# Row-by-row fetch path on the sync queue: its cadence, lead, ring and semaphore counts, together with the order of work in the closing pairs

A Trainium2 kernel in Tile, reviewed for correctness before it was run.

## The reference

~~~python
import numpy as np
import jax
import jax.numpy as jnp
def _softmax(x, axis=-1):
    return jax.nn.softmax(x, axis=axis)
def _gelu(x):
    return jax.nn.gelu(x, approximate=True)
def _silu(x):
    return jax.nn.silu(x)
def _sigmoid(x):
    return jax.nn.sigmoid(x)
def _layernorm(x, axis=-1, eps=1e-5):
    m = jnp.mean(x, axis=axis, keepdims=True)
    v = jnp.var(x, axis=axis, keepdims=True)
    return (x - m) / jnp.sqrt(v + eps)
def _scatter_add(tgt, idx, src, axis=0):
    return tgt.at[idx].add(src)
def _segment_sum(src, seg, n):
    return jax.ops.segment_sum(src, seg, n)
kernel_name = 'mk_rec_standalone_d1_rec_7086f9'
def setup_inputs(seed: int = 0):
    np.random.seed(seed)
    _w = jnp.asarray
    def _rec_inputs():
        import jax
        import jax.numpy as jnp
        _rk = jax.random.key(seed)
        r_batch_user = jnp.stack([jax.random.randint(jax.random.fold_in(jax.random.fold_in(_rk, 1), 0), (16384,), 18, 99999, jnp.int32), jax.random.randint(jax.random.fold_in(jax.random.fold_in(_rk, 1), 1), (16384,), 0, 99995, jnp.int32), jax.random.randint(jax.random.fold_in(jax.random.fold_in(_rk, 1), 2), (16384,), 0, 99985, jnp.int32), jax.random.randint(jax.random.fold_in(jax.random.fold_in(_rk, 1), 3), (16384,), 4, 99995, jnp.int32), jax.random.randint(jax.random.fold_in(jax.random.fold_in(_rk, 1), 4), (16384,), 6, 99990, jnp.int32), jax.random.randint(jax.random.fold_in(jax.random.fold_in(_rk, 1), 5), (16384,), 6, 100000, jnp.int32), jax.random.randint(jax.random.fold_in(jax.random.fold_in(_rk, 1), 6), (16384,), 12, 99990, jnp.int32), jax.random.randint(jax.random.fold_in(jax.random.fold_in(_rk, 1), 7), (16384,), 2, 99999, jnp.int32), jax.random.randint(jax.random.fold_in(jax.random.fold_in(_rk, 1), 8), (16384,), 1, 99986, jnp.int32), jax.random.randint(jax.random.fold_in(jax.random.fold_in(_rk, 1), 9), (16384,), 14, 99993, jnp.int32), jax.random.randint(jax.random.fold_in(jax.random.fold_in(_rk, 1), 10), (16384,), 13, 99999, jnp.int32), jax.random.randint(jax.random.fold_in(jax.random.fold_in(_rk, 1), 11), (16384,), 5, 99957, jnp.int32), jax.random.randint(jax.random.fold_in(jax.random.fold_in(_rk, 1), 12), (16384,), 1, 100001, jnp.int32), jax.random.randint(jax.random.fold_in(jax.random.fold_in(_rk, 1), 13), (16384,), 12, 99995, jnp.int32), jax.random.randint(jax.random.fold_in(jax.random.fold_in(_rk, 1), 14), (16384,), 13, 100001, jnp.int32), jax.random.randint(jax.random.fold_in(jax.random.fold_in(_rk, 1), 15), (16384,), 30, 99998, jnp.int32), jax.random.randint(jax.random.fold_in(jax.random.fold_in(_rk, 1), 16), (16384,), 18, 100001, jnp.int32), jax.random.randint(jax.random.fold_in(jax.random.fold_in(_rk, 1), 17), (16384,), 12, 100000, jnp.int32), jax.random.randint(jax.random.fold_in(jax.random.fold_in(_rk, 1), 18), (16384,), 1, 99997, jnp.int32), jax.random.randint(jax.random.fold_in(jax.random.fold_in(_rk, 1), 19), (16384,), 8, 100001, jnp.int32), jax.random.randint(jax.random.fold_in(jax.random.fold_in(_rk, 1), 20), (16384,), 12, 100000, jnp.int32), jax.random.randint(jax.random.fold_in(jax.random.fold_in(_rk, 1), 21), (16384,), 37, 99995, jnp.int32), jax.random.randint(jax.random.fold_in(jax.random.fold_in(_rk, 1), 22), (16384,), 7, 99989, jnp.int32), jax.random.randint(jax.random.fold_in(jax.random.fold_in(_rk, 1), 23), (16384,), 0, 100000, jnp.int32), jax.random.randint(jax.random.fold_in(jax.random.fold_in(_rk, 1), 24), (16384,), 9, 99998, jnp.int32), jax.random.randint(jax.random.fold_in(jax.random.fold_in(_rk, 1), 25), (16384,), 6, 99989, jnp.int32), jax.random.randint(jax.random.fold_in(jax.random.fold_in(_rk, 1), 26), (16384,), 5, 99998, jnp.int32), jax.random.randint(jax.random.fold_in(jax.random.fold_in(_rk, 1), 27), (16384,), 5, 99996, jnp.int32), jax.random.randint(jax.random.fold_in(jax.random.fold_in(_rk, 1), 28), (16384,), 6, 99984, jnp.int32), jax.random.randint(jax.random.fold_in(jax.random.fold_in(_rk, 1), 29), (16384,), 19, 99963, jnp.int32), jax.random.randint(jax.random.fold_in(jax.random.fold_in(_rk, 1), 30), (16384,), 3, 99967, jnp.int32), jax.random.randint(jax.random.fold_in(jax.random.fold_in(_rk, 1), 31), (16384,), 44, 99980, jnp.int32), jax.random.randint(jax.random.fold_in(jax.random.fold_in(_rk, 1), 32), (16384,), 6, 99998, jnp.int32), jax.random.randint(jax.random.fold_in(jax.random.fold_in(_rk, 1), 33), (16384,), 29, 99988, jnp.int32), jax.random.randint(jax.random.fold_in(jax.random.fold_in(_rk, 1), 34), (16384,), 52, 99996, jnp.int32), jax.random.randint(jax.random.fold_in(jax.random.fold_in(_rk, 1), 35), (16384,), 27, 100001, jnp.int32), jax.random.randint(jax.random.fold_in(jax.random.fold_in(_rk, 1), 36), (16384,), 0, 99997, jnp.int32), jax.random.randint(jax.random.fold_in(jax.random.fold_in(_rk, 1), 37), (16384,), 7, 99980, jnp.int32), jax.random.randint(jax.random.fold_in(jax.random.fold_in(_rk, 1), 38), (16384,), 9, 99998, jnp.int32), jax.random.randint(jax.random.fold_in(jax.random.fold_in(_rk, 1), 39), (16384,), 21, 99998, jnp.int32), jax.random.randint(jax.random.fold_in(jax.random.fold_in(_rk, 1), 40), (16384,), 0, 99994, jnp.int32), jax.random.randint(jax.random.fold_in(jax.random.fold_in(_rk, 1), 41), (16384,), 3, 99997, jnp.int32), jax.random.randint(jax.random.fold_in(jax.random.fold_in(_rk, 1), 42), (16384,), 8, 99991, jnp.int32), jax.random.randint(jax.random.fold_in(jax.random.fold_in(_rk, 1), 43), (16384,), 19, 99987, jnp.int32), jax.random.randint(jax.random.fold_in(jax.random.fold_in(_rk, 1), 44), (16384,), 20, 99994, jnp.int32), jax.random.randint(jax.random.fold_in(jax.random.fold_in(_rk, 1), 45), (16384,), 22, 99981, jnp.int32), jax.random.randint(jax.random.fold_in(jax.random.fold_in(_rk, 1), 46), (16384,), 12, 99991, jnp.int32), jax.random.randint(jax.random.fold_in(jax.random.fold_in(_rk, 1), 47), (16384,), 4, 99984, jnp.int32), jax.random.randint(jax.random.fold_in(jax.random.fold_in(_rk, 1), 48), (16384,), 20, 99995, jnp.int32), jax.random.randint(jax.random.fold_in(jax.random.fold_in(_rk, 1), 49), (16384,), 22, 100001, jnp.int32), jax.random.randint(jax.random.fold_in(jax.random.fold_in(_rk, 1), 50), (16384,), 2, 99996, jnp.int32), jax.random.randint(jax.random.fold_in(jax.random.fold_in(_rk, 1), 51), (16384,), 14, 99985, jnp.int32), jax.random.randint(jax.random.fold_in(jax.random.fold_in(_rk, 1), 52), (16384,), 4, 99996, jnp.int32), jax.random.randint(jax.random.fold_in(jax.random.fold_in(_rk, 1), 53), (16384,), 9, 99978, jnp.int32), jax.random.randint(jax.random.fold_in(jax.random.fold_in(_rk, 1), 54), (16384,), 7, 99994, jnp.int32), jax.random.randint(jax.random.fold_in(jax.random.fold_in(_rk, 1), 55), (16384,), 20, 99984, jnp.int32), jax.random.randint(jax.random.fold_in(jax.random.fold_in(_rk, 1), 56), (16384,), 23, 99994, jnp.int32), jax.random.randint(jax.random.fold_in(jax.random.fold_in(_rk, 1), 57), (16384,), 6, 99993, jnp.int32), jax.random.randint(jax.random.fold_in(jax.random.fold_in(_rk, 1), 58), (16384,), 22, 99991, jnp.int32), jax.random.randint(jax.random.fold_in(jax.random.fold_in(_rk, 1), 59), (16384,), 3, 99995, jnp.int32), jax.random.randint(jax.random.fold_in(jax.random.fold_in(_rk, 1), 60), (16384,), 9, 99988, jnp.int32), jax.random.randint(jax.random.fold_in(jax.random.fold_in(_rk, 1), 61), (16384,), 4, 99991, jnp.int32), jax.random.randint(jax.random.fold_in(jax.random.fold_in(_rk, 1), 62), (16384,), 13, 99992, jnp.int32), jax.random.randint(jax.random.fold_in(jax.random.fold_in(_rk, 1), 63), (16384,), 17, 99981, jnp.int32), jax.random.randint(jax.random.fold_in(jax.random.fold_in(_rk, 1), 64), (16384,), 5, 99997, jnp.int32), jax.random.randint(jax.random.fold_in(jax.random.fold_in(_rk, 1), 65), (16384,), 12, 99990, jnp.int32), jax.random.randint(jax.random.fold_in(jax.random.fold_in(_rk, 1), 66), (16384,), 46, 99984, jnp.int32), jax.random.randint(jax.random.fold_in(jax.random.fold_in(_rk, 1), 67), (16384,), 9, 99960, jnp.int32), jax.random.randint(jax.random.fold_in(jax.random.fold_in(_rk, 1), 68), (16384,), 26, 99988, jnp.int32)], axis=1)
        r_batch_label = jax.random.randint(jax.random.fold_in(_rk, 2), (16384, 1), 1, 99989, jnp.int32)
        return r_batch_user, r_batch_label
    r_batch_user, r_batch_label = _rec_inputs()
    def _L0_rec_setup():
        import jax, jax.numpy as jnp
        import numpy as np
        ITEM_NUM = 100000
        E = 96
        FG = [20, 20, 10, 10, 2, 2, 2, 1, 1, 1]
        F = sum(FG)
        G = len(FG)
        B = 8192
        EPS_DICE = 1e-09
        EPS_BN = 1e-05
        def _bn_eval(x, eps):
            return x * (1.0 / np.sqrt(1.0 + eps))
        def _dice(x, alpha, eps):
            p = jax.nn.sigmoid(_bn_eval(x, eps))
            return (alpha * (1.0 - p) + p) * x
        def _forward(batch_user, batch_label, emb, W1, b1, a1, W2, b2, W3, b3, Wf1, bf1, af1, Wf2, bf2, af2, Wf3, bf3, window):
            u = emb[batch_user]
            ql = emb[batch_label[:, 0]]
            q = jnp.broadcast_to(ql[:, None, :], u.shape)
            z = jnp.concatenate([q, u, q - u, q * u], axis=-1)
            h = _dice(z @ W1 + b1, a1, EPS_DICE)
            h = h @ W2 + b2
            att = h @ W3 + b3
            eff = (batch_user < ITEM_NUM)[..., None]
            pre = jnp.where(eff, u * att, 0.0)
            pooled = jnp.einsum('gf,bfe->bge', window, pre).reshape(u.shape[0], G * E)
            x = jnp.concatenate([pooled, ql], axis=-1)
            h = _dice(_bn_eval(x @ Wf1 + bf1, EPS_BN), af1, EPS_DICE)
            h = _dice(_bn_eval(h @ Wf2 + bf2, EPS_BN), af2, EPS_DICE)
            return h @ Wf3 + bf3
        key = jax.random.key(seed)
        k = jax.random.split(key, 16)
        def xav(kk, shape):
            return jax.random.normal(kk, shape, jnp.float32) * np.sqrt(2.0 / (shape[0] + shape[1]))
        emb = jax.random.normal(k[0], (ITEM_NUM + 1, E), jnp.float32) * 0.0001
        W1 = xav(k[1], (4 * E, 64))
        b1 = jnp.zeros((64,), jnp.float32)
        a1 = jax.random.uniform(k[2], (64,), jnp.float32)
        W2 = xav(k[3], (64, 16))
        b2 = jnp.zeros((16,), jnp.float32)
        W3 = xav(k[4], (16, 1))
        b3 = jnp.zeros((1,), jnp.float32)
        Wf1 = xav(k[5], ((G + 1) * E, 200))
        bf1 = jnp.zeros((200,), jnp.float32)
        af1 = jax.random.uniform(k[6], (200,), jnp.float32)
        Wf2 = xav(k[7], (200, 80))
        bf2 = jnp.zeros((80,), jnp.float32)
        af2 = jax.random.uniform(k[8], (80,), jnp.float32)
        Wf3 = xav(k[9], (80, 1))
        bf3 = jnp.zeros((1,), jnp.float32)
        wm = np.zeros((G, F), np.float32)
        s = 0
        for i, f in enumerate(FG):
            wm[i, s:s + f] = 1.0
            s += f
        window = jnp.asarray(wm)
        batch_user = jax.random.randint(k[10], (B, F), 0, ITEM_NUM + 1)
        batch_label = jax.random.randint(k[11], (B, 1), 0, ITEM_NUM)
        return dict(batch_user=batch_user, batch_label=batch_label, emb=emb, W1=W1, b1=b1, a1=a1, W2=W2, b2=b2, W3=W3, b3=b3, Wf1=Wf1, bf1=bf1, af1=af1, Wf2=Wf2, bf2=bf2, af2=af2, Wf3=Wf3, bf3=bf3, window=window)
    _L0_rec_all = _L0_rec_setup()
    _L0_rec_in = {k: v for k, v in _L0_rec_all.items() if k in ('emb', 'W1', 'b1', 'a1', 'W2', 'b2', 'W3', 'b3', 'Wf1', 'bf1', 'af1', 'Wf2', 'bf2', 'af2', 'Wf3', 'bf3', 'window', )}
    del _L0_rec_all
    return {
        "r_batch_user": r_batch_user,
        "r_batch_label": r_batch_label,
        "L0_rec_emb": _L0_rec_in["emb"],
        "L0_rec_W1": _L0_rec_in["W1"],
        "L0_rec_b1": _L0_rec_in["b1"],
        "L0_rec_a1": _L0_rec_in["a1"],
        "L0_rec_W2": _L0_rec_in["W2"],
        "L0_rec_b2": _L0_rec_in["b2"],
        "L0_rec_W3": _L0_rec_in["W3"],
        "L0_rec_b3": _L0_rec_in["b3"],
        "L0_rec_Wf1": _L0_rec_in["Wf1"],
        "L0_rec_bf1": _L0_rec_in["bf1"],
        "L0_rec_af1": _L0_rec_in["af1"],
        "L0_rec_Wf2": _L0_rec_in["Wf2"],
        "L0_rec_bf2": _L0_rec_in["bf2"],
        "L0_rec_af2": _L0_rec_in["af2"],
        "L0_rec_Wf3": _L0_rec_in["Wf3"],
        "L0_rec_bf3": _L0_rec_in["bf3"],
        "L0_rec_window": _L0_rec_in["window"],
    }
def reference(r_batch_user, r_batch_label, L0_rec_emb, L0_rec_W1, L0_rec_b1, L0_rec_a1, L0_rec_W2, L0_rec_b2, L0_rec_W3, L0_rec_b3, L0_rec_Wf1, L0_rec_bf1, L0_rec_af1, L0_rec_Wf2, L0_rec_bf2, L0_rec_af2, L0_rec_Wf3, L0_rec_bf3, L0_rec_window):
    import jax
    import jax.numpy as jnp
    def _L0_rec_ref(batch_user, batch_label, emb, W1, b1, a1, W2, b2, W3, b3, Wf1, bf1, af1, Wf2, bf2, af2, Wf3, bf3, window):
        import jax, jax.numpy as jnp
        import numpy as np
        ITEM_NUM = 100000
        E = 96
        FG = [20, 20, 10, 10, 2, 2, 2, 1, 1, 1]
        F = sum(FG)
        G = len(FG)
        B = 8192
        EPS_DICE = 1e-09
        EPS_BN = 1e-05
        def _bn_eval(x, eps):
            return x * (1.0 / np.sqrt(1.0 + eps))
        def _dice(x, alpha, eps):
            p = jax.nn.sigmoid(_bn_eval(x, eps))
            return (alpha * (1.0 - p) + p) * x
        def _forward(batch_user, batch_label, emb, W1, b1, a1, W2, b2, W3, b3, Wf1, bf1, af1, Wf2, bf2, af2, Wf3, bf3, window):
            u = emb[batch_user]
            ql = emb[batch_label[:, 0]]
            q = jnp.broadcast_to(ql[:, None, :], u.shape)
            z = jnp.concatenate([q, u, q - u, q * u], axis=-1)
            h = _dice(z @ W1 + b1, a1, EPS_DICE)
            h = h @ W2 + b2
            att = h @ W3 + b3
            eff = (batch_user < ITEM_NUM)[..., None]
            pre = jnp.where(eff, u * att, 0.0)
            pooled = jnp.einsum('gf,bfe->bge', window, pre).reshape(u.shape[0], G * E)
            x = jnp.concatenate([pooled, ql], axis=-1)
            h = _dice(_bn_eval(x @ Wf1 + bf1, EPS_BN), af1, EPS_DICE)
            h = _dice(_bn_eval(h @ Wf2 + bf2, EPS_BN), af2, EPS_DICE)
            return h @ Wf3 + bf3
        return _forward(batch_user, batch_label, emb, W1, b1, a1, W2, b2, W3, b3, Wf1, bf1, af1, Wf2, bf2, af2, Wf3, bf3, window)
    y = _L0_rec_ref(r_batch_user, r_batch_label, L0_rec_emb, L0_rec_W1, L0_rec_b1, L0_rec_a1, L0_rec_W2, L0_rec_b2, L0_rec_W3, L0_rec_b3, L0_rec_Wf1, L0_rec_bf1, L0_rec_af1, L0_rec_Wf2, L0_rec_bf2, L0_rec_af2, L0_rec_Wf3, L0_rec_bf3, L0_rec_window)
    return y
~~~

## The kernel before

This version passed the check below.

~~~python
from contextlib import ExitStack
import numpy as np
import concourse.bass as bass
import concourse.tile as tile
from concourse import mybir
from concourse._compat import with_exitstack
from concourse.masks import make_identity
F32 = mybir.dt.float32
I32 = mybir.dt.int32
U8 = mybir.dt.uint8
AF = mybir.ActivationFunctionType
ALU = mybir.AluOpType
PSUM = bass.MemoryType.PSUM
P = 128
B, F, E, G = 16384, 69, 96, 10
ITEM_NUM = 100000
H1, H2 = 64, 16
D1, D2 = 200, 80
DH = D1 // 2
BLK = 512
NBLK = B // BLK
NQ = BLK // P
NT = F * NQ
NCOL = NT + NQ
NPAIR = NBLK * F // 2
S_DICE = float(1.0 / np.sqrt(1.0 + 1e-9))
S_BN = float(1.0 / np.sqrt(1.0 + 1e-5))
NIDS = 4
NUT, NQUT = 8, 6
CLOSE = 9
HALVES = slice(0, BLK // 2), slice(BLK // 2, BLK)
NV = 4
PER_BANK = 512 // F
ROW_BYTES = 4 * E
SLOT = 3
SP_STEPS = 17
SP_FIRST = 8
SP_AHEAD = 24
SP_CHUNKS = [2 * (int(SP_STEPS * s) + SP_FIRST) + 1 for s in range(64)]
SP_RING = 4
ACT_ROWS = 8
ACT_FIRST = 4
ACT_GROUP = 3
ACT_AHEAD = 5
ACT_CHUNKS = [2 * ((s + 1) * P // ACT_ROWS + ACT_AHEAD) for s in range(0)]
ACT_RING = 4
SINGLES = SP_CHUNKS + ACT_CHUNKS
NSB = (len(SINGLES) + P - 1) // P
NSEM = 4
RING_BYTES = 4096
def chunk_of(c):
    return divmod(c, F)
class Pack:
    def __init__(self, **shapes):
        self.places, self.width = {}, 0
        for name, (row, n, m) in shapes.items():
            self.places[name] = slice(row, row + n), slice(self.width, self.width + m)
            self.width += m
    def of(self, tile, name):
        p, c = self.places[name]
        return tile[p, c]
    def fill(self, **values):
        t = np.zeros((P, self.width), np.float32)
        for name, v in values.items():
            p, c = self.places[name]
            t[p, c] = v
        return t
NEAR = Pack(
    W1=(0, E, 4 * H1),
    b1=(E, 1, H1),
    a1=(0, P, 1),
    W2T=(0, H2, 2 * H1),
    W3=(0, H2, 1),
    b2=(0, H2, 1),
    b3=(0, P, 1),
)
FAR = Pack(
    Wq=(0, E, D1),
    Wf2=(0, DH, 2 * D2),
    Wf3=(0, D2, 1),
    bf1=(0, DH, 2),
    af1=(0, DH, 2),
    bf2=(0, D2, 1),
    af2=(0, D2, 1),
    bf3=(0, P, 1),
)
FIELDS = Pack(
    Wg=(0, P, D1 // NV * E),
    window=(0, P, F),
)
@with_exitstack
def rec_kernel(
    ctx: ExitStack,
    tc: tile.TileContext,
    idx0: bass.AP,
    idx: bass.AP,
    emb: bass.AP,
    rows: bass.AP,
    single_rows: bass.AP,
    near: bass.AP,
    far: bass.AP,
    fields: bass.AP,
    out: bass.AP,
    ring: bass.AP,
):
    nc = tc.nc
    row_bytes = rows.bitcast(U8).rearrange("(o n) k -> o (n k)", o=1)
    const = ctx.enter_context(tc.tile_pool(name="const", bufs=1))
    ipool = ctx.enter_context(tc.tile_pool(name="ipool", bufs=2))
    upool = ctx.enter_context(tc.tile_pool(name="upool", bufs=19))
    ypool = ctx.enter_context(tc.tile_pool(name="ypool", bufs=3))
    ppool = ctx.enter_context(tc.tile_pool(name="ppool", bufs=6))
    bpool = ctx.enter_context(tc.tile_pool(name="bpool", bufs=2))
    xpool = ctx.enter_context(tc.tile_pool(name="xpool", bufs=1))
    ids = {0: const.tile([P, NCOL], I32, name="ids0")}
    nc.sync.dma_start(out=ids[0], in_=idx0)
    def load_ids(n):
        t = ipool.tile([P, NIDS, NCOL], I32, tag="ids", name=f"ids{n}")
        nc.sync.dma_start(out=t.rearrange("p b n -> p (b n)"), in_=idx[(n - 1) // NIDS])
        for k in range(NIDS):
            ids[n + k] = t[:, k, :]
    offsets = const.tile([P, NSB, P], I32, name="offsets")
    nc.sync.dma_start(out=offsets.rearrange("p b r -> p (b r)"), in_=single_rows)
    nc.vector.tensor_scalar(offsets, offsets, 3, None, ALU.mult)
    nc.vector.tensor_scalar(offsets, offsets, 7, None, ALU.logical_shift_left)
    wn = const.tile([P, NEAR.width], F32, name="wn")
    nc.sync.dma_start(out=wn, in_=near)
    wf = const.tile([P, FAR.width], F32, name="wf")
    nc.sync.dma_start(out=wf, in_=far)
    wv = const.tile([P, FIELDS.width], F32, name="wv")
    nc.sync.dma_start(out=wv, in_=fields)
    ident = const.tile([P, P], F32, name="ident")
    make_identity(nc, ident)
    w1 = NEAR.of(wn, "W1").rearrange("e (k h) -> e k h", h=H1)
    Cq = const.tile([E + 1, H1], F32, name="Cq")
    nc.vector.tensor_add(Cq[0:E, :], w1[:, 0, :], w1[:, 2, :])
    nc.vector.tensor_copy(Cq[E : E + 1], NEAR.of(wn, "b1"))
    AW = const.tile([P, H1], F32, name="AW")
    nc.vector.memset(AW[E:P, :], 0.0)
    nc.vector.tensor_copy(AW[E:P, 0 : H1 // 2], ident[E:P, E:P])
    nc.vector.tensor_sub(AW[0:E], w1[:, 1, :], w1[:, 2, :])
    BW = const.tile([P, H1], F32, name="BW")
    nc.vector.memset(BW[E:P, :], 0.0)
    nc.vector.tensor_copy(BW[E:P, H1 // 2 : H1], ident[E:P, E:P])
    nc.vector.tensor_copy(BW[0:E], w1[:, 3, :])
    uTs = [const.tile([P, BLK], F32, name=f"uT{i}") for i in range(NUT)]
    quTs = [const.tile([P, BLK], F32, name=f"quT{i}") for i in range(NQUT)]
    cT = const.tile([P, 2, BLK], F32, name="cT")
    qTs = []
    for i in range(2):
        t = const.tile([E + 1, BLK], F32, name=f"qT{i}")
        nc.vector.memset(t[E : E + 1, :], 1.0)
        qTs.append(t)
    a1c = NEAR.of(wn, "a1")
    na1c = const.tile([P, 1], F32, name="na1c")
    nc.vector.tensor_scalar(na1c, a1c, -1.0, 1.0, ALU.mult, ALU.add)
    w3 = NEAR.of(wn, "W3")
    w3b = const.tile([H2, E], F32, name="w3b")
    nc.vector.tensor_copy(w3b, w3.to_broadcast([H2, E]))
    b2m = const.tile([H2, P], F32, name="b2m")
    nc.vector.tensor_copy(b2m, NEAR.of(wn, "b2").to_broadcast([H2, P]))
    vrep = const.tile([P, E], F32, name="vrep")
    bb = const.tile([P, 1], F32, name="bb")
    wq = FAR.of(wf, "Wq")
    wf2 = FAR.of(wf, "Wf2").rearrange("e (k n) -> e k n", n=D2)
    wf3 = FAR.of(wf, "Wf3")
    bf1c = [FAR.of(wf, "bf1")[:, i : i + 1] for i in range(2)]
    af1c = [FAR.of(wf, "af1")[:, i : i + 1] for i in range(2)]
    bf2c = FAR.of(wf, "bf2")
    af2c = FAR.of(wf, "af2")
    bf3c = FAR.of(wf, "bf3")
    res = const.tile([P, NBLK * NQ], F32, name="res")
    def dice_weights(b, a, name):
        sb, sa, sna = (const.tile(list(b.shape), F32, name=f"{name}_{k}") for k in range(3))
        nc.vector.tensor_scalar_mul(sb, b, S_BN * S_DICE)
        nc.vector.tensor_scalar_mul(sa, a, S_BN)
        nc.vector.tensor_scalar(sna, a, -S_BN, S_BN, ALU.mult, ALU.add)
        return sb, sa, sna
    dice1 = [dice_weights(b, a, f"dice1_{i}") for i, (b, a) in enumerate(zip(bf1c, af1c))]
    dice2 = dice_weights(bf2c, af2c, "dice2")
    with tc.tile_pool(name="prep_ps", bufs=1, space=PSUM) as pps:
        pv = pps.tile([P, E], F32, name="pv")
        nc.tensor.matmul(pv, NEAR.of(wn, "W2T"), w3b, start=True, stop=True)
        nc.vector.tensor_copy(vrep, pv)
        pb = pps.tile([P, 1], F32, name="pb")
        nc.tensor.matmul(pb, b2m, w3, start=True, stop=True)
        nc.vector.tensor_add(bb, pb, NEAR.of(wn, "b3"))
    ps_tr = ctx.enter_context(tc.tile_pool(name="ps_tr", bufs=2, space=PSUM))
    ps_h = ctx.enter_context(tc.tile_pool(name="ps_h", bufs=2, space=PSUM))
    ps_x = ctx.enter_context(tc.tile_pool(name="ps_x", bufs=2, space=PSUM))
    ps_p = ctx.enter_context(tc.tile_pool(name="ps_p", bufs=1, space=PSUM))
    V = const.tile([E, F, D1], F32, name="V")
    wg = FIELDS.of(wv, "Wg").rearrange("p (n e) -> p n e", e=E)
    window = FIELDS.of(wv, "window")
    def field_weights(k):
        x, q = divmod(k, NV)
        x0, x1 = x * PER_BANK, min((x + 1) * PER_BANK, D1 // NV)
        pv = ps_x.tile([E, PER_BANK, F], F32, tag="x", name=f"pV{k}")[:, 0 : x1 - x0, :]
        at = slice(32 * q, 32 * q + G)
        for x in range(x0, x1):
            nc.tensor.matmul(pv[:, x - x0, :], wg[at, x, :], window[at], start=True, stop=True)
        copy = nc.scalar.copy if k % 2 else nc.vector.tensor_copy
        n = q * (D1 // NV)
        copy(V[:, :, n + x0 : n + x1], pv.rearrange("e n f -> e f n"))
    def gather(table, dst, index):
        nc.gpsimd.indirect_dma_start(
            out=dst,
            out_offset=None,
            in_=table,
            in_offset=bass.IndirectOffsetOnAxis(ap=index, axis=0),
        )
    def call(f, *args):
        return lambda: f(*args)
    places = {}
    class Singles:
        def __init__(self, name, engine, kind, chunks, first, buffers, group):
            self.name, self.engine, self.kind, self.group = name, engine, kind, group
            self.chunks, self.first, self.buffers = chunks, first, buffers
            self.sems = [tc.alloc_semaphore(f"{name}{k}") for k in range(NSEM)]
            self.given = [0] * NSEM
        def load(self, s, start):
            i, stop = self.first + s, min(P, start + self.group)
            _, values = nc.values_load_multi_w_load_instructions(
                offsets[i % P : i % P + 1, i // P, start:stop],
                engines=[self.kind],
                min_val=0,
                max_val=ITEM_NUM * ROW_BYTES,
                skip_runtime_bounds_check_because="offsets of rows of the table",
            )
            self.values = dict(enumerate(values, start))
        def fetch(self, s, start, stop):
            b, k = self.buffers[s % len(self.buffers)], s % NSEM
            for r in range(start, stop):
                if r % self.group == 0:
                    self.load(s, r)
                d = self.engine.dma_start(
                    out=ring[r : r + 1, b], in_=row_bytes[:, bass.ds(self.values[r], ROW_BYTES)]
                ).then_inc(self.sems[k], 16)
                tc.no_tile_sem_insts.add(d.ins.name)
                tc.declare_no_dep(d.ins, group=f"ring{b}", reason="a buffer's readers have waited for its rows")
                fresh.setdefault(b, []).append(d.ins)
            if stop == P:
                for ins in fresh.pop(b):
                    tc.add_to_no_dep_group(f"ring{b}", ins)
                self.given[k] += 16 * P
                places[self.chunks[s]] = b, self.sems[k], self.given[k]
    fresh = {}
    def single(c, t):
        return places.get(c) if t == SLOT else None
    def wait_for_single(c, t):
        if single(c, t):
            nc.tensor.wait_ge(*single(c, t)[1:])
    def read_rows(op, out, u, c, t, other, **how):
        at = single(c, t)
        ins = op(out, ring[:, at[0]].bitcast(F32) if at else u[:, 4 * (c % 2) + t, :], other, **how)
        if at:
            tc.declare_no_dep(ins.ins, group=f"ring{at[0]}", reason="waited for by semaphore")
    def head_gather(n):
        q = bpool.tile([P, NQ, E], F32, tag="q", name=f"q{n}")
        for k in range(NQ):
            gather(emb, q[:, k, :], ids[n][:, NT + k : NT + k + 1])
        return q
    def head_turn(n, q):
        pq = ps_x.tile([E, BLK], F32, tag="x", name=f"pq{n}")
        for k in range(NQ):
            nc.tensor.transpose(pq[:, k * P : (k + 1) * P], q[:, k, :], ident)
        nc.vector.tensor_copy(qTs[n % 2][0:E, 0:BLK], pq)
    def head_rows(n):
        for h in range(2):
            pc = ps_x.tile([P, BLK], F32, tag="x", name=f"pc{n}_{h}")
            nc.tensor.matmul(
                pc[E:P, :], Cq[:, h * H1 // 2 : (h + 1) * H1 // 2], qTs[n % 2], start=True, stop=True
            )
            nc.vector.tensor_copy(cT[E:P, h, :], pc[E:P])
    def label_rows(c):
        k = c % F
        places = [(uTs, NUT), (quTs, NQUT)]
        return [
            lambda t=t, h=h, m=m: nc.scalar.copy(t[c % m][E:P, :], cT[E:P, h, :])
            for h, (t, m) in enumerate(places)
            if k < m
        ]
    def fetch(i, between={}):
        u = upool.tile([P, 8, E], F32, tag="u", name=f"u{i}")
        for j in range(2):
            c = 2 * i + j
            n, k = chunk_of(c)
            ptr = ps_tr.tile([E, BLK], F32, tag="tr", name=f"ptr{c}")
            for t in range(NQ):
                for work in between.get((j, t), ()):
                    work()
                if single(c, t):
                    wait_for_single(c, t)
                else:
                    gather(rows, u[:, 4 * j + t, :], ids[n][:, 4 * k + t : 4 * k + t + 1])
                read_rows(nc.tensor.transpose, ptr[:, t * P : (t + 1) * P], u, c, t, ident)
            nc.vector.tensor_copy(uTs[c % NUT][0:E], ptr)
            nc.vector.tensor_tensor(quTs[c % NQUT][0:E], ptr, qTs[n % 2][0:E], ALU.mult)
    def hidden(i):
        ph = ps_h.tile([P, BLK], F32, tag="h", name=f"ph{i}")
        sums = [(2 * i + j, ph[j * H1 : (j + 1) * H1, :]) for j in range(2)]
        for c, p in sums:
            nc.tensor.matmul(p, AW, uTs[c % NUT], start=True, stop=False)
        for c, p in sums:
            nc.tensor.matmul(p, BW, quTs[c % NQUT], start=False, stop=True)
        y = ypool.tile([P, BLK], F32, tag="y", name=f"y{i}")
        nc.scalar.activation(y, ph, AF.Sigmoid, scale=S_DICE)
        phs[i], ys[i] = ph, y
    def gate(i):
        nc.scalar.activation(ys[i], ys[i], AF.Identity, bias=a1c, scale=na1c)
        nc.vector.tensor_mul(ys[i], phs.pop(i), ys[i])
    def attend(c):
        i, j = divmod(c, 2)
        pa = ps_x.tile([E, BLK], F32, tag="x", name=f"pa{c}")
        at = slice(j * H1, (j + 1) * H1)
        nc.tensor.matmul(pa, vrep[at], ys[i][at], start=True, stop=True)
        pres[c] = ppool.tile([E, BLK], F32, tag="pre", name=f"pre{c}")
        nc.vector.scalar_tensor_tensor(pres[c], pa, bb[0:E], uTs[c % NUT][0:E], ALU.add, ALU.mult)
    def top1(c):
        n, k = chunk_of(c)
        if k == 0:
            p1s[n] = [ps_p.tile([DH, BLK], F32, tag=f"p{h}", name=f"p1_{n}_{h}") for h in range(2)]
            for h, p in enumerate(p1s[n]):
                nc.tensor.matmul(p, wq[:, h * DH : (h + 1) * DH], qTs[n % 2][0:E], start=True, stop=False)
        pre = pres.pop(c)
        for h, p in enumerate(p1s[n]):
            nc.tensor.matmul(p, V[:, k, h * DH : (h + 1) * DH], pre, start=False, stop=(k == F - 1))
    def top1_last(n):
        for s in HALVES:
            for k in (F - 2, F - 1):
                for h, p in enumerate(p1s[n]):
                    weights = V[:, k, h * DH : (h + 1) * DH]
                    nc.tensor.matmul(p[:, s], weights, pres[n * F + k][:, s], start=False, stop=(k == F - 1 and s is HALVES[1]))
    def top1_gates(n):
        x1s[n] = xpool.tile([DH, 2, BLK], F32, tag="x1", name=f"x1_{n}")
        gs = [xpool.tile([DH, BLK], F32, tag=f"g{h}", name=f"g1_{n}_{h}") for h in range(2)]
        def first(h):
            nc.scalar.activation(gs[h], p1s[n][h], AF.Sigmoid, bias=dice1[h][0], scale=S_BN * S_DICE)
        def second(h):
            _, sa, sna = dice1[h]
            nc.scalar.activation(gs[h], gs[h], AF.Identity, bias=sa, scale=sna)
            nc.vector.scalar_tensor_tensor(x1s[n][:, h, :], p1s[n][h], bf1c[h], gs[h], ALU.add, ALU.mult)
        return [call(f, h) for f in (first, second) for h in range(2)]
    def top2(n):
        x2 = xpool.tile([D2, BLK], F32, tag="x2", name=f"x2_{n}")
        g2 = xpool.tile([DH, BLK], F32, tag="g0", name=f"g2_{n}")[0:D2]
        p2 = ps_x.tile([D2, BLK], F32, tag="x", name=f"p2_{n}")
        for i in range(2):
            nc.tensor.matmul(p2, wf2[:, i, :], x1s[n][:, i, :], start=(i == 0), stop=(i == 1))
        x2s[n] = x2
        sb, sa, sna = dice2
        def first():
            nc.scalar.activation(g2, p2, AF.Sigmoid, bias=sb, scale=S_BN * S_DICE)
        def second():
            nc.scalar.activation(g2, g2, AF.Identity, bias=sa, scale=sna)
            nc.vector.scalar_tensor_tensor(x2, p2, bf2c, g2, ALU.add, ALU.mult)
        return [first, second]
    def top3(n):
        x2 = x2s.pop(n)
        p3 = ps_x.tile([P, NQ], F32, tag="x", name=f"p3_{n}")
        for k in range(NQ):
            nc.tensor.matmul(p3[:, k : k + 1], x2[:, k * P : (k + 1) * P], wf3, start=True, stop=True)
        nc.vector.tensor_scalar(res[:, n * NQ : (n + 1) * NQ], p3, bf3c, None, ALU.add)
    def store(n0, n1):
        p4 = ps_x.tile([n1 - n0, P], F32, tag="x", name=f"p4_{n0}")
        nc.tensor.transpose(p4, res[:, n0:n1], ident)
        r = ypool.tile([P, BLK], F32, tag="y", name=f"r{n0}")[0 : n1 - n0, 0:P]
        nc.vector.tensor_copy(r, p4)
        nc.sync.dma_start(out=out[n0 * P : n1 * P].rearrange("(m p) o -> m (p o)", p=P), in_=r)
    def finish():
        n = NBLK - 1
        x1 = xpool.tile([DH, 2, BLK], F32, tag="x1", name="x1_last")
        g1 = [xpool.tile([DH, BLK], F32, tag=f"g{h}", name=f"g1_last_{h}") for h in range(2)]
        x2 = xpool.tile([D2, BLK], F32, tag="x2", name="x2_last")
        g2 = ypool.tile([P, BLK], F32, tag="y", name="g2_last")[0:D2]
        r = ypool.tile([P, BLK], F32, tag="y", name="r_last")[0:1]
        p2 = [ps_x.tile([D2, BLK // 2], F32, tag="x", name=f"p2_last_{k}") for k in range(2)]
        p3 = [ps_h.tile([1, BLK // 2], F32, tag="h", name=f"p3_last_{k}") for k in range(2)]
        sb, sa, sna = dice2
        for s in HALVES:
            for h in range(2):
                nc.scalar.activation(
                    g1[h][:, s], p1s[n][h][:, s], AF.Sigmoid, bias=dice1[h][0], scale=S_BN * S_DICE
                )
            nc.scalar.activation(g1[0][:, s], g1[0][:, s], AF.Identity, bias=dice1[0][1], scale=dice1[0][2])
            nc.vector.tensor_scalar(g1[1][:, s], g1[1][:, s], dice1[1][2], dice1[1][1], ALU.mult, ALU.add)
            for h in (1, 0):
                nc.vector.scalar_tensor_tensor(
                    x1[:, h, s], p1s[n][h][:, s], bf1c[h], g1[h][:, s], ALU.add, ALU.mult
                )
        for s, p in zip(HALVES, p2):
            for h in (1, 0):
                nc.tensor.matmul(p, wf2[:, h, :], x1[:, h, s], start=(h == 1), stop=(h == 0))
            nc.scalar.activation(g2[:, s], p, AF.Sigmoid, bias=sb, scale=S_BN * S_DICE)
            nc.vector.tensor_scalar(g2[:, s], g2[:, s], sna, sa, ALU.mult, ALU.add)
            nc.vector.scalar_tensor_tensor(x2[:, s], p, bf2c, g2[:, s], ALU.add, ALU.mult)
        for s, p in zip(HALVES, p3):
            nc.tensor.matmul(p, wf3, x2[:, s], start=True, stop=True)
            nc.vector.tensor_scalar(r[:, s], p, bf3c[0:1], None, ALU.add)
        nc.sync.dma_start(out=out[n * BLK :].rearrange("p o -> o p"), in_=r)
    pres, p1s, x1s, x2s, qs, phs, ys = ({} for _ in range(7))
    plan = {}
    def at(step, *work):
        plan.setdefault(step, []).extend(work)
    by_sync = Singles("sp", nc.sync, mybir.EngineType.SP, SP_CHUNKS, 0, range(SP_RING), 32)
    for s, m in enumerate(SP_CHUNKS):
        at(max(0, m // 2 - SP_AHEAD), lambda s=s: by_sync.fetch(s, 0, P))
    by_scalar = Singles(
        "act",
        nc.scalar,
        mybir.EngineType.Activation,
        ACT_CHUNKS,
        len(SP_CHUNKS),
        range(SP_RING, SP_RING + ACT_RING),
        32,
    )
    def scalar_rows(i, first, last):
        row, stop = (min(i * ACT_ROWS + n, len(ACT_CHUNKS) * P) for n in (first, last))
        while row < stop:
            s, start = divmod(row, P)
            n = min(P - start, stop - row)
            by_scalar.fetch(s, start, start + n)
            row += n
    c = NPAIR - CLOSE
    last = NPAIR - 1
    gates, tops2, tops3 = {}, {}, {}
    late = []
    def tops(step, chunks):
        for m in chunks:
            at(step, call(top1, m))
            n, k = chunk_of(m)
            if k == F - 1:
                gates[step], tops2[step + 1], tops3[step + 2] = n, n, n
    def busy(i):
        jobs = []
        if i in gates:
            jobs += top1_gates(gates[i])
        if i in tops2:
            jobs += top2(tops2[i])
        if i in tops3:
            top3(tops3[i])
        for m in (2 * i - 2, 2 * i - 1):
            if m >= F:
                jobs += label_rows(m)
        rows = [(r, min(r + ACT_GROUP, ACT_ROWS)) for r in range(ACT_FIRST if i >= 2 else 0, ACT_ROWS, ACT_GROUP)]
        while rows or jobs:
            if rows and i < c:
                scalar_rows(i, *rows.pop(0))
            else:
                rows = []
            if jobs:
                jobs.pop(0)()
    for i in range(c):
        if i >= 2:
            at(i, call(hidden, i - 2), call(scalar_rows, i, 0, ACT_FIRST))
        if i >= 3:
            at(i, call(attend, 2 * i - 6), call(attend, 2 * i - 5))
        if i >= 2:
            at(i, call(gate, i - 2))
        if i >= 4:
            due = late + [2 * i - 8, 2 * i - 7]
            late = [due.pop()] if due[-1] % F == 0 else []
            tops(i, due)
        at(i, call(busy, i), call(fetch, i))
    def hide(k):
        hidden(k)
        gate(k)
    def attends(k):
        attend(2 * k)
        attend(2 * k + 1)
    def both(k):
        return [2 * k, 2 * k + 1]
    at(c, call(hide, c - 2), call(attends, c - 3))
    tops(c, late + both(c - 4))
    at(c, call(fetch, c, {(1, 0): [call(hide, c - 1)]}))
    at(c + 1, call(attends, c - 2))
    tops(c + 1, both(c - 3))
    at(c + 1, call(attends, c - 1))
    tops(c + 1, both(c - 2))
    at(c + 1, call(fetch, c + 1, {(1, 0): [call(hide, c)]}))
    for i in range(c + 2, c + 5):
        tops(i, both(i - 3))
        at(i, call(attends, i - 2), call(fetch, i, {(1, 0): [call(hide, i - 1)]}))
    i = c + 5
    tops(i, both(i - 3))
    at(i, call(attends, i - 2))
    for i in range(c + 5, NPAIR):
        between = {
            (0, 2): [call(hide, i - 1)],
            (0, 3): [call(top1, 2 * i - 4)],
            (1, 0): [call(top1, 2 * i - 3)],
            (1, 2): [call(attends, i - 1)],
        }
        at(i, call(fetch, i, between))
    at(last, call(store, 0, (NBLK - 1) * NQ))
    at(NPAIR, call(top1, 2 * last - 2), call(hide, last), call(top1, 2 * last - 1))
    at(NPAIR, call(attends, last), call(top1_last, NBLK - 1), finish)
    for n in range(NBLK):
        first = n * F // 2
        if n > 0:
            if n % NIDS == 1:
                at(max(0, first - 50), call(load_ids, n))
            at(first - 14, lambda n=n: qs.__setitem__(n, head_gather(n)))
            at(first - 11, lambda n=n: head_turn(n, qs.pop(n)))
            at(first - 9, call(head_rows, n))
    for k in range(NV * ((D1 // NV + PER_BANK - 1) // PER_BANK)):
        at(k // 8, call(field_weights, k))
    with tc.manual_schedule():
        qs[0] = head_gather(0)
        head_turn(0, qs.pop(0))
        head_rows(0)
        for m in range(NUT):
            for job in label_rows(m):
                job()
        for i in range(NPAIR + 1):
            for work in plan.pop(i, []):
                work()
    assert not plan
def kernel(**inputs):
    import concourse.bacc as bacc
    from concourse.bass_utils import run_bass_kernel_spmd
    x = {k.removeprefix("L0_rec_").removeprefix("r_"): np.asarray(v) for k, v in inputs.items()}
    user = x["batch_user"].reshape(NBLK, NQ, P, F).transpose(0, 2, 3, 1).reshape(NBLK, P, NT)
    labels = x["batch_label"].reshape(NBLK, NQ, P).transpose(0, 2, 1)
    ids = np.concatenate([user, labels], axis=2)
    groups = np.concatenate([ids[1:], ids[:1]], axis=0).reshape(-1, NIDS, P, NCOL)
    def side_by_side(a, n):
        return a.reshape(n, -1, a.shape[1]).transpose(1, 0, 2).reshape(-1, n * a.shape[1])
    singles = np.zeros((P, NSB, P), np.int32)
    for s, m in enumerate(SINGLES):
        n, k = chunk_of(m)
        singles[s % P, s // P] = ids[n][:, 4 * k + SLOT]
    wg, wv = np.zeros((NV, 32, D1 // NV, E), np.float32), np.zeros((NV, 32, F), np.float32)
    wg[:, :G] = x["Wf1"][: G * E].reshape(G, E, NV, D1 // NV).transpose(2, 0, 3, 1)
    wv[:, :G] = x["window"]
    arrays = {
        "idx0": ids[0],
        "idx": groups.transpose(0, 2, 1, 3).reshape(-1, P, NIDS * NCOL),
        "emb": x["emb"],
        "rows": np.concatenate([x["emb"][:ITEM_NUM], np.zeros((1, E), np.float32)], axis=0),
        "single_rows": singles.reshape(P, -1),
        "near": NEAR.fill(
            W1=side_by_side(x["W1"], 4),
            b1=x["b1"],
            a1=np.tile(x["a1"], 2)[:, None],
            W2T=np.tile(x["W2"].T, 2),
            W3=x["W3"],
            b2=x["b2"][:, None],
            b3=x["b3"],
        ),
        "far": FAR.fill(
            Wq=x["Wf1"][G * E :],
            Wf2=side_by_side(x["Wf2"], 2),
            Wf3=x["Wf3"],
            bf1=x["bf1"].reshape(2, DH).T,
            af1=x["af1"].reshape(2, DH).T,
            bf2=x["bf2"][:, None],
            af2=x["af2"][:, None],
            bf3=x["bf3"],
        ),
        "fields": FIELDS.fill(Wg=wg.reshape(P, -1), window=wv.reshape(P, F)),
    }
    arrays = {f"in_{k}": np.ascontiguousarray(v) for k, v in arrays.items()}
    nc = bacc.Bacc("TRN2", target_bir_lowering=False, num_devices=1, dynamic_dma_scratch_size=RING_BYTES)
    args = [
        nc.dram_tensor(k, v.shape, mybir.dt.from_np(v.dtype), kind="ExternalInput").ap() for k, v in arrays.items()
    ]
    out = nc.dram_tensor("out_0", (B, 1), F32, kind="ExternalOutput").ap()
    ring = nc.alloc_sbuf_tensor("ring", [P, SP_RING + ACT_RING, ROW_BYTES], U8).ap()
    with tile.TileContext(nc) as tc:
        rec_kernel(tc, *args, out, ring)
    r = run_bass_kernel_spmd(nc, [arrays], core_ids=[0])
    return r.results[0]["out_0"]
~~~

## The change

The indirect gathers on GpSimd are the busy resource, so more of them move to the sync engine, which fetches the 128 rows of one slot with plain register-addressed DMAs. Twice as many chunks (128 instead of 64, one every 8.5 pairs) are served this way, with a shorter lead of 16 steps and a ring of six buffers backed by six semaphores. The unused scalar-queue ring shrinks to one buffer. In the last pairs the hidden layer and one top-layer product are issued one transpose earlier to shorten the tail.

~~~diff
--- before.py
+++ after.py
@@ -32,22 +32,22 @@
 NV = 4
 PER_BANK = 512 // F
 ROW_BYTES = 4 * E
 SLOT = 3
-SP_STEPS = 17
+SP_STEPS = 8.5
 SP_FIRST = 8
-SP_AHEAD = 24
-SP_CHUNKS = [2 * (int(SP_STEPS * s) + SP_FIRST) + 1 for s in range(64)]
-SP_RING = 4
+SP_AHEAD = 16
+SP_CHUNKS = [2 * (int(SP_STEPS * s) + SP_FIRST) + 1 for s in range(128)]
+SP_RING = 6
 ACT_ROWS = 8
 ACT_FIRST = 4
 ACT_GROUP = 3
 ACT_AHEAD = 5
 ACT_CHUNKS = [2 * ((s + 1) * P // ACT_ROWS + ACT_AHEAD) for s in range(0)]
-ACT_RING = 4
+ACT_RING = 1
 SINGLES = SP_CHUNKS + ACT_CHUNKS
 NSB = (len(SINGLES) + P - 1) // P
-NSEM = 4
+NSEM = 6
 RING_BYTES = 4096
 def chunk_of(c):
     return divmod(c, F)
 class Pack:
@@ -485,10 +485,10 @@
     tops(i, both(i - 3))
     at(i, call(attends, i - 2))
     for i in range(c + 5, NPAIR):
         between = {
-            (0, 2): [call(hide, i - 1)],
-            (0, 3): [call(top1, 2 * i - 4)],
+            (0, 1): [call(hide, i - 1)],
+            (0, 2): [call(top1, 2 * i - 4)],
             (1, 0): [call(top1, 2 * i - 3)],
             (1, 2): [call(attends, i - 1)],
         }
         at(i, call(fetch, i, between))
~~~

## The check

The check is the build for the chip, then a run in the instruction-level simulator with its race detector on. The run must end, and the outputs must be finite and agree with the reference within bounds. The ways it can end:

A. it passes
B. a data race: two accesses to the same memory (SBUF, PSUM or DRAM) that nothing orders, a PSUM bank conflict among them
C. a semaphore race: a wait that different increments can meet, or an increment or clear that is not ordered with a wait and can change what the wait sees
D. deadlock or hang: instructions wait on each other for ever, whether the build finds the cycle, the simulator stops, or the run times out
E. NaN or inf turns up in an output or on the way
F. wrong values: finite, but they differ from the reference by more than the check allows
G. a read of memory that was never written or still holds another tile's data, or an access out of bounds
H. the build refuses the kernel: no space, an operand or instruction that the hardware rules do not allow, or a check of the builder such as low-precision accumulation
I. the chip stops the program with an error

## The review, before the run

**Ring buffer reuse (highest risk).** `fetch` uses `b = s % 6` and `k = s % 6`, so buffer and semaphore still rotate together. Fetch s+6 writes the buffer that the transpose of chunk s reads.
- The DMAs are excused only from the members of `ring{b}`. Those members are earlier DMAs, put there by `add_to_no_dep_group`. The transpose is never added, so Tile still orders the write after the read.
- Use of s falls at step `int(8.5*s)+8`. Fetch s+6 is issued 51 − 16 = 35 steps later, so the wait points backwards in program order.
- The old spacing was 68 − 24 = 44 steps. Both are safe, and no cycle forms on the in-order SP queue.

**Semaphore counts.** Each fetch adds 128 × 16 = 2048, and `given[k]` is the running total used by `nc.tensor.wait_ge`.
- Increments of fetch s+6 cannot begin until the transpose after the wait for s has run, so a wait counts only its own rows. The Trainium skill's DMA page ("DMA: Bandwidth & Descriptors") warns that a partial count proves nothing. Here every wait needs the full total.
- Had `NSEM` stayed 4 with six buffers, s and s+4 would share a semaphore with no ordering between them. It was raised to 6, so this does not arise.
- The largest total grows. Semaphores 0 and 1 serve 22 fetches, giving 45056, against 16 × 2048 = 32768 before. A signed 16-bit limit would already have refused 32768, and 45056 fits in unsigned 16 bits. This is the place that deserves the least trust, because no line of the code states the limit.
- Twelve semaphores are allocated in place of eight, which is small beside the 256 on the core, of which some are reserved.

**Indices.** The last chunk is 2 × (1079 + 8) + 1 = 2175, below 2208. Its pair 1087 lies before `c` = 1095, so the closing steps hold no single.
- `NSB` is (128 + 127) // 128 = 1, and `i % P` reaches 127 with `i // P` = 0. `singles` is filled for all 128 rows.
- `by_scalar.first` is 128, which would index block 1, but `ACT_CHUNKS` is empty and `scalar_rows` yields `row == stop == 0`. `load` is never called there.
- All chunks are odd, so `int` on the half steps changes only the spacing.

**Publication before use.** `places` is set when `fetch` is traced. Fetches 0 and 1 both land on step 0 and are used at steps 8 and 16. Every later fetch is traced 16 steps before its use. No chunk can skip its gather without a ring buffer behind it, and the unwritten `u[:, 7, :]` is not read.

**SP queue order.** `load_ids(1)` now follows 256 row DMAs at step 0 instead of 128. Neither fetch waits on PE, so it is only later. Its first user is `head_gather(1)` at step 20. A slow SP would stall PE but close no loop.

**Registers.** Groups of 32 values are loaded and consumed in order on SP, as before. Two adjacent fetches in SP's stream are not new.

**SBUF and dtype.** The ring goes from 8 × 384 to 7 × 384 bytes per partition, so space is released. Every slot starts at a multiple of 384, which is aligned for the F32 bitcast. Offset arithmetic is unchanged: 300000 is exact in fp32 and the shift by 7 gives at most 38.4 M, matching `max_val`.

**Closing pairs.** `hide(i - 1)` before transpose 1 needs `uTs` and `quTs` written at the end of `fetch(i-1)`; those vector operations need no later PE work. `top1(2 * i - 4)` uses `pres` from `attends(i - 2)`, issued in the previous pair, or directly before the loop when i = c + 5. The relative order hide, top1, top1, attends is kept, so slot order in `ps_h`, `ps_x` and `ppool` is unchanged. `top1_last` still receives its last two `pres`.

**Numerics.** The same rows reach the same transposes, and the order of accumulation is unchanged.

Chances: A 0.92, B 0.015, C 0.015, D 0.015, E 0.003, F 0.007, G 0.005, H 0.015, I 0.005.

Forecast: A.

## The result

The version passed the check. It also gave the right result on a Trainium2 chip.

## An earlier try

An earlier version of this change failed with a semaphore race:

~~~text
SemaphoreRace: SP (I-3622) increments semaphore 100:sp0 from 2048 to 2064 and is not ordered after PE (I-1737)'s wait for it >= 2048, which can be met by SP (I-279) (incremented it to 16), SP (I-280) (incremented it to 32), SP (I-281) (incremented it to 48), SP (I-282) (incremented it to 64), SP (I-283) (incremented it to 80), SP (I-284) (incremented it to 96), SP (I-285) (incremented it to 112), SP (I-286) (incremented it to 128), SP (I-287) (incremented it to 144), SP (I-288) (incremented it to 160), SP (I-289) (incremented it to 176), SP (I-290) (incremented it to 192), SP (I-291) (incremented it to 208), SP (I-292) (incremented it to 224), SP (I-293) (incremented it to 240), SP (I-294) (incremented it to 256), SP (I-295) (incremented it to 272), SP (I-296) (incremented it to 288), SP (I-297) (incremented it to 304), SP (I-298) (incremented it to 320), SP (I-299) (incremented it to 336), SP (I-300) (incremented it to 352), SP (I-301) (incremented it to 368), SP (I-302) (incremented it to 384), SP (I-303) (incremented it to 400), SP (I-304) (incremented it to 416), SP (I-305) (incremented it to 432), SP (I-306) (incremented it to 448), SP (I-307) (incremented it to 464), SP (I-308) (incremented it to 480), SP (I-309) (incremented it to 496), SP (I-310) (incremented it to 512),  [cut]
~~~

From that version to this one:

~~~diff
--- before.py
+++ after.py
@@ -46,7 +46,7 @@
 ACT_RING = 1
 SINGLES = SP_CHUNKS + ACT_CHUNKS
 NSB = (len(SINGLES) + P - 1) // P
-NSEM = 4
+NSEM = 6
 RING_BYTES = 4096
 def chunk_of(c):
     return divmod(c, F)
~~~

## Which parts matter

Each of these was run through the same check:

- the change without its part at lines 36 to 40 (from `SP_STEPS = 17`) of the kernel before: passed the check
- the change without its part at lines 46 to 49 (from `ACT_RING = 4`) of the kernel before: failed with a semaphore race ("SemaphoreRace: SP (I-3622) increments semaphore 100:sp0 from 2048 to 2064 and is not ordered after PE (I-1737)'s wait for it >= 2048, which can be met by SP (I-279) (incremented it to 16), SP (I-280) (incremented it to 32), SP (I-281) (incremented it to 48), SP (I-282) (incremented it to 64), SP (I-283) (incremented it to 80), SP (I-284) (incremented it to 96), SP (I-285) (incremented it to 112), SP (I-286) (incremented it to 128), SP (I-287) (incremented it to 144), SP (I-288) (incremented it to 160), SP (I-289) (incremented it to 176), SP (I-290) (incr")
- the change without its part at lines 489 to 490 (from `(0, 2): [call(hide, i - 1)],`) of the kernel before: passed the check

## Why

**One inequality carries the change.** `fetch` rotates buffers by `s % len(self.buffers)` and semaphores by `s % NSEM`. What holds SP back from a later fetch until PE has passed an earlier wait is buffer reuse: its rows must not land before the transpose that read the old rows. So it keeps two fetches sharing a semaphore apart if the buffer has come round by then, which means `NSEM` must be at least `SP_RING`.

**With six and six.** The second fetch on `sp0` is s = 6, and it writes buffer 0. `tc.add_to_no_dep_group(f"ring{b}", ins)` puts only the row DMAs in the group. The transposes are excused from those DMAs but are not added themselves, so a later fetch into the buffer still depends on them.

On PE each such transpose follows `nc.tensor.wait_ge(*single(c, t)[1:])`. Increments beyond 2048 on `sp0` therefore come after the wait for 2048. Fetch s+6 is traced 51 − 16 = 35 steps after the use of s, so the dependency points backwards and closes no loop.

**With four semaphores and six buffers.** The earlier try differs only in `NSEM = 4`, and it failed. Fetch 0 gives 128 × 16 = 2048, so the increment "from 2048 to 2064" is the first row of the next fetch on `sp0`, which is s = 4.

Fetch 4 is traced at step 42 − 16 = 26, after the use of fetch 0 at step 8, but code order across engines orders nothing. Buffer 4 has never been read at that point, so no transpose holds SP. A wait for 2048 could then be met partly by rows of fetch 4.

**The runs with a part left out agree.**
- Keeping `ACT_RING = 4` and `NSEM = 4` gave the same race. `ACT_RING` is 1 in the earlier try and 4 here, so it is not what decides.
- Keeping the old cadence and `SP_RING = 4` with `NSEM = 6` passed. There, fetch s+4 waits for the transpose of s, and fetch s+6 follows s+4 in SP's queue.
- Keeping the old places in the closing pairs passed, so both schedules pass the check.

**Totals.** 128 fetches over six semaphores give semaphores 0 and 1 22 fetches each, a total of 45056, against 32768 before. The simulator and the chip both accepted that total.

**Publication.** Fetches 0 and 1 are traced at step 0 and used at steps 8 and 16. Later ones are traced 16 steps ahead. `places` is therefore filled before `single(c, t)` asks for it. The last chunk, 2175, lies in pair 1087, before `c` = 1095.

**Indices.** `NSB` is 1 and `i` ends at 127, so `offsets` is read within bounds. With `ACT_CHUNKS` empty, block 1 is never indexed.

**Closing pairs.** `hide(i - 1)` moves one transpose earlier, yet what it reads was written by the end of `fetch(i - 1)`. `top1(2 * i - 4)` uses `pres` from `attends(i - 2)`, issued in the pair before or just ahead of the loop.

**Not settled.** The reading of the no-dependency calls rests on the code and on the race detector's silence. No run shows the largest count that a semaphore may hold. `NSEM = 5` with six buffers was not run; by the argument above it should fail too. No timing is shown, so whether the change gains speed is open.

## On a chip

The version gave the right result on a Trainium2 chip, but that shows only the interleavings which occurred there; the ordering argument rests on the code and the race detector. The Trainium skill's page "DMA: Bandwidth & Descriptors" reports stale data on trn2 when two DMAs in flight shared a semaphore, so a right result on a chip alone would not have cleared the four-semaphore version, whose chip run is not shown.

## The review in hindsight

The forecast was right. The deciding step was to ask what holds SP back from the next fetch on the same semaphore: "Increments of fetch s+6 cannot begin until the transpose after the wait for s has run". It was derived from which instructions join `ring{b}`, not from the distance of 35 steps alone.

The review also stated the counterexample: "Had `NSEM` stayed 4 with six buffers, s and s+4 would share a semaphore with no ordering between them." The earlier try failed in just that way, on the increment from 2048 to 2064.

The place it trusted least was the total of 45056. That did no harm, and the simulator and the chip both accepted the value. The tighter constraint was the relation between `NSEM` and `SP_RING`. The review treated it as matched rotation ("buffer and semaphore still rotate together"), but equality is not needed: the run with `SP_RING = 4` and `NSEM = 6` passed. The condition here is that the semaphore cycle is no shorter than the buffer cycle, given one in-order issuing queue.

## What to carry to other kernels

When a ring of DMA buffers grows, check the ring of completion semaphores with it: if only buffer reuse holds the issuer back, and each transfer has its own wait for the running total up to it, there must be at least as many semaphores as buffers. Find the next transfer on the same semaphore and name the instruction that keeps its first increment behind the earlier wait; a later place in the code is not enough across engines. Pay most attention to the first trip round the ring, where a fresh buffer has no reader to wait for.
